# State-space token mixing, multi-head attention and a routed expert layer

A Trainium2 kernel in raw Bass, and a series of changes to it. Each change is traced through the code, then its result is given.

The kernel first runs a state-space stage over the sequence and writes its rows to DRAM, then processes the tokens in two halves of 2048. Each half is normalised in groups of four 128-token tiles, goes through 16 attention heads, and then through six routed and two shared experts, whose outputs Vector adds into `acc`. Tensor does the products and transposes into eight PSUM banks, Scalar rounds operands to their high parts, Vector and Pool form the low parts, and `three` combines them. Every engine runs its own instruction queue, and only semaphore counts, such as `o_done`, `o_added`, `xn_turned`, `x_hi` and `x_split`, order one queue against another. The last expert steps of a half also normalise the first group of the next half.

## The kernel

This version passes the check below. Parts that the changes do not touch are left out, as marked.

~~~python
from contextlib import ExitStack
import numpy as np
import concourse.bass as bass
from concourse import mybir
f32 = mybir.dt.float32
f32r = mybir.dt.float32r
ALU = mybir.AluOpType
ACT = mybir.ActivationFunctionType
AX = mybir.AxisListType.X
P = 128
HD, NS, SEQ, CH = 64, 64, 512, 64
QH, GH = 16, 4
NQ, NG = HD // QH, QH // GH
INV = 10
DBL = 8
XC = 2 ** DBL
D, NHEAD, DH = 512, 16, 128
KC = D // P
TOK = CH * HD
HALVES = 2
TH = TOK // HALVES
TG = 512
NTG, TPG = TH // TG, TG // P
NT = TH // P
T = HD
NEXP, TOPK, HID = 8, 6, 256
NSH = 2
HC = HID // P
ITEMS = NHEAD + TOPK + NSH
SCALE = float(DH) ** -0.5
MASKED = -1e30
EPS = 1e-5
WCOLS = 2 * KC * HID + HC * D
ACOLS = 3 * KC * DH + D
SCOLS = KC * HID + HC * D
class Steps:
    def __init__(self, names):
        self.at = {n: i + 1 for i, n in enumerate(names)}
        self.n = len(names)
    def after(self, q, *name):
        return q * self.n + self.at[name]
def ssm_steps():
    G = range(NG)
# ... lines 44 to 68 left out
def ssm_program(nc, ins, hbuf, m, s):
    PE, DV, AC = ssm_steps()
    SR = m["zmat"]
    ET = m["zmat_t"]
    lo, hi = slice(0, 64), slice(64, 128)
    def grp(g):
        return slice(g * GH, (g + 1) * GH)
    def bank_a(g):
        return m["bank"][g][:, :]
    def bank_b(g):
        return m["bank"][NG + g][:, :]
    def a4(g, cols):
        return bank_a(g)[:, 0:GH * cols].rearrange("p (h c) -> p h c", h=GH)
    def b4(g, cols):
        return bank_b(g)[:, 0:GH * cols].rearrange("p (h c) -> p h c", h=GH)
    def heads(q):
        return bass.ds(q * QH, QH)
    def half_dt(q, cols, count=QH, at=0):
        return m["hdt"][:, bass.ds(q * QH + at, count)].unsqueeze(2).to_broadcast([P, count, cols])
    def sync(e, after_first):
        e.dma_start(m["hdt"][:, :], ins["log_dt"].partition_broadcast(P)).then_inc(s["small_in"][0], 16)
        e.dma_start(m["b_all"][:, 0:HD], ins["b"]).then_inc(s["small_in"][1], 16)
        def load(q):
            for k, (dst, src) in enumerate(((m["a_all"], "a"), (m["at_all"], "at"), (m["c_all"], "c"))):
                e.dma_start(dst[:, heads(q), :], ins[src][:, heads(q), :]).then_inc(s["ssm_in"][k], 16)
# ... lines 94 to 113 left out
    def vector(e):
# ... lines 115 to 123 left out
        with e.Fori(0, NQ) as q:
# ... lines 125 to 141 left out
            for g in range(NG):
                e.wait_ge(s["act"], AC.after(q, "G", g))
                v.tensor_reduce(m["rowsum"][:, grp(g)], SR[:, grp(g), 0:128], axis=AX, op=ALU.add,
                                apply_absolute_value=True).then_inc(s["dve"], 1)
            e.wait_ge(s["norm_ready"], q + 1)
            v.reciprocal(m["alpha"][:, :], m["norm"][:, :]).then_inc(s["link"], 1)
            e.wait_ge(s["link"], links * q + 4)
            for g in range(NG):
# ... lines 150 to 171 left out
            def transposed(j, g):
                e.wait_ge(s["pe"], PE.after(q, "T", j, g))
                v.tensor_copy(ET[:, grp(g), :], b4(g, 128)).then_inc(s["dve"], 1)
# ... lines 175 to 198 left out
    def scalar(e, beside_inverse):
        c = nc.scalar
        e.wait_ge(s["small_in"][0], 16)
        c.activation(m["hdt"][:, :], m["hdt"][:, :], ACT.Exp).then_inc(s["link_a"], 1)
        e.wait_ge(s["link_a"], 1)
        c.activation(m["hdt"][:, :], m["hdt"][:, :], ACT.Copy, scale=0.5).then_inc(s["dt_ready"], 1)
        def rotate(z):
            c.activation(z[lo, :, 64:128], z[hi, :, 0:64], ACT.Copy, scale=-1.0)
            return c.activation(z[hi, :, 64:128], z[lo, :, 0:64], ACT.Copy)
        with e.Fori(0, NQ) as q:
            for g in range(NG):
                e.wait_ge(s["dve"], DV.after(q, "B", g))
                rotate(SR[:, grp(g), :]).then_inc(s["act"], 1)
            for g in range(NG):
                e.wait_ge(s["dve"], DV.after(q, "G", g))
                rotate(SR[:, grp(g), :]).then_inc(s["act"], 1)
            beside_inverse(q)
            for k in range(INV - 1):
                for g in range(NG):
                    e.wait_ge(s["dve"], DV.after(q, "S", k, g))
                    rotate(SR[:, grp(g), :]).then_inc(s["act"], 1)
            for g in range(NG):
                e.wait_ge(s["dve"], DV.after(q, "P", g))
                rotate(SR[:, grp(g), :]).then_inc(s["act"], 1)
            for j in range(DBL):
                n = 2 ** j
                for g in range(NG):
                    e.wait_ge(s["dve"], DV.after(q, "K", j, g))
                    rotate(SR[:, grp(g), :]).then_inc(s["act"], 1)
                    if n < 64:
                        c.activation(SR[:, grp(g), 128 + n:128 + 2 * n], a4(g, 128)[:, :, 64:64 + n],
                                     ACT.Copy).then_inc(s["act"], 1)
                    elif n == 64:
                        c.activation(m["xk"][:, grp(g), 0:n], SR[:, grp(g), 128:192], ACT.Copy)
                        c.activation(m["xk"][:, grp(g), n:2 * n], a4(g, 128)[:, :, 64:128], ACT.Copy).then_inc(s["act"], 1)
                    else:
                        c.activation(m["xk"][:, grp(g), n:2 * n], b4(g, n), ACT.Copy).then_inc(s["act"], 1)
            for g in range(NG):
                e.wait_ge(s["pe"], PE.after(q, "Y", g))
                c.activation(m["cy"][:, grp(g), 64:128], a4(g, 128)[:, :, 0:64], ACT.Copy).then_inc(s["act"], 1)
            e.wait_ge(s["outb_free"], q + 1)
            for g in range(NG):
                e.wait_ge(s["pe"], PE.after(q, "F", g))
                c.activation(m["outb"][:, g * GH + 2:g * GH + 4, :],
                             bank_b(g).rearrange("p (h c) -> p h c", h=2), ACT.Copy).then_inc(s["act"], 1)
    def gpsimd(e, beside_inverse):
        with e.Fori(0, NQ) as q:
# ... lines 246 to 249 left out
            beside_inverse(q)
    def tensor(e):
        mm = nc.tensor.matmul
        def s_and_third(h):
            return SR[:, h, :].rearrange("p (b c) -> p b c", b=3)[:, 0:3:2, :]
        with e.Fori(0, NQ) as q:
# ... lines 256 to 272 left out
            def transpose(j, g):
                if j == 0:
                    e.wait_ge(s["act"], AC.after(q, "P", g))
                else:
                    e.wait_ge(s["dve"], DV.after(q, "K", j - 1, g))
                    e.wait_ge(s["act"], AC.after(q, "X", j - 1, g))
                for i in range(GH):
                    last = nc.tensor.transpose(b4(g, 128)[:, i, :], SR[:, g * GH + i, 0:128], m["ident"][:, :])
                last.then_inc(s["pe"], 1)
# ... lines 282 to 291 left out
            for j in range(DBL):
                n = 2 ** j
                for g in range(NG):
                    e.wait_ge(s["dve"], DV.after(q, "b", g) if j == 0 else DV.after(q, "T", j, g))
                    for i in range(GH):
                        h = g * GH + i
# ... lines 298 to 307 left out
            for g in range(NG):
                e.wait_ge(s["act"], AC.after(q, "X", DBL - 1, g))
                for i in range(GH):
                    h = g * GH + i
                    last = mm(a4(g, 128)[:, i, :], SR[:, h, 0:128], m["cy"][:, h, :], start=True, stop=True)
                last.then_inc(s["pe"], 1)
            for g in range(NG):
                e.wait_ge(s["act"], AC.after(q, "Y", g))
                for i in range(GH):
                    h = g * GH + i
                    bank = bank_a(g) if i < 2 else bank_b(g)
                    last = mm(bank[:, (i % 2) * XC:(i % 2 + 1) * XC], m["cy"][:, h, :], m["xk"][:, h, :],
                              start=True, stop=True)
                last.then_inc(s["pe"], 1)
    return dict(sync=sync, store=store, vector=vector, scalar=scalar, gpsimd=gpsimd, tensor=tensor)
def token_program(nc, ins, hbuf, wscr, out, m, s):
    HU, VU = NHEAD * NTG, (TOPK + NSH) * NTG
    BQ, BK, BV, BS, BT, BY, BO0, BO1 = (m["bank"][i][:, :] for i in range(8))
    BO = [BO0, BO1, BT, BY]
    BL = [BO0, BO1]
    BR = [BT, BY]
    BG, BU = [BQ, BV], [BK, BS]
    def tile_cols(t):
        return slice(t * P, (t + 1) * P)
    def group_cols(tg):
        return slice(tg * TG, (tg + 1) * TG)
    def pairs(bank):
        return bank.rearrange("p (i c) -> p i c", i=TPG)
    def w_proj(k, which):
        return slice((which * KC + k) * DH, (which * KC + k + 1) * DH)
    W_OUT = slice(3 * KC * DH, ACOLS)
    def w_hid(k, which, j):
        at = (which * KC + k) * HID + j * P
        return slice(at, at + P)
    def w_down(j, shared):
        at = (1 if shared else 2) * KC * HID + j * D
        return slice(at, at + D)
    def three(out_ap, hi, lo, rhi, rlo, start, stop):
        nc.tensor.matmul(out_ap, hi, rhi, start=start, stop=False)
        nc.tensor.matmul(out_ap, hi, rlo, start=False, stop=False)
        return nc.tensor.matmul(out_ap, lo, rhi, start=False, stop=stop)
    def split_hi(dst, src):
        return nc.scalar.activation(dst, src, ACT.Copy)
    def split_lo(dst, src, hi):
        return nc.vector.tensor_tensor(dst, src, hi.bitcast(f32), ALU.subtract)
    def pieces(cols):
        step = -(-cols // 3 // P) * P
        return [(a, min(a + step, cols)) for a in range(0, cols, step)]
    def item_hi(e, n, par, cols, k):
        a, b = pieces(cols)[k]
        e.wait_ge(s["raw_loaded"], 16 * (n + 1))
        e.wait_ge(s["o_done"], 16 * (n - 1) + 1)
        nc.scalar.activation(m["whi"][:, par, a:b], m["raw"][:, a:b], ACT.Copy).then_inc(s["w_hi"], 1)
    def item_lo(e, n, par, cols, bias, between=()):
        for k, (a, b) in enumerate(pieces(cols)):
            e.wait_ge(s["w_hi"], 3 * n + k + 1)
            last = nc.gpsimd.tensor_tensor(m["wlo"][:, par, a:b], m["raw"][:, a:b],
                                           m["whi"][:, par, a:b].bitcast(f32), ALU.subtract)
            if bias and k == 2:
                last = nc.gpsimd.tensor_copy(m["ebias"][:, par, 0:bias], m["raw"][:, cols:cols + bias])
            if k < len(between):
                between[k]()
        last.then_inc(s["w_ready"], 1)
    def norm_group(hf, phase, tg):
        return (hf * 2 + phase) * NTG + tg
    def dve_stats(e, hf, phase, tg):
        v, g = nc.vector, norm_group(hf, phase, tg)
        if phase == 0:
            e.wait_ge(s["acc_loaded"][tg], 16 * (hf + 1))
        else:
            e.wait_ge(s["o_added"], 4 * (hf * (HU + VU) + HU - NTG + tg + 1) + 4)
        for i in range(TPG):
            last = v.bn_stats(m["stats"][:, i, :], m["acc"][:, tg * TPG + i, :])
        last.then_inc(s["ln_stats"], 1)
        e.wait_ge(s["ln_stats"], g + 1)
        e.sem_inc(s["turn_dve"], 1)
        for i in range(TPG):
            last = v.bn_aggr(m["mean_var"][:, i, :], m["stats"][:, i, :])
        last.then_inc(s["ln_aggr"], 1)
    def dve_normalise(e, hf, phase, tg, i):
        g = norm_group(hf, phase, tg)
        if i == 0:
            e.wait_ge(s["ln_rstd"], g + 1)
            e.sem_inc(s["turn_dve"], 1)
        e.wait_ge(s["xn_turned"], g * TPG + i + 1)
        e.sem_inc(s["turn_dve"], 1)
        nc.vector.tensor_scalar(m["xn"][:, i % 2, :], m["acc"][:, tg * TPG + i, :], m["mean_var"][:, i, 0:1],
                                m["rstd"][:, i:i + 1], ALU.subtract, ALU.mult).then_inc(s["xn_ready"], 1)
    def dve_norm(e, hf, phase, tg, i):
        tile = norm_group(hf, phase, tg) * TPG + i
        e.wait_ge(s["x_hi"], tile + 1)
        cols = tile_cols(tg * TPG + i)
        split_lo(m["xlo"][:, :, cols], pairs(BL[i % 2]), m["xhi"][:, :, cols]).then_inc(s["x_split"], 1)
    def dve_norm_alone(e, hf, phase, tg):
        dve_normalise(e, hf, phase, tg, 0)
        if phase == 1:
            dve_gate(e, hf, tg - 1)
        for i in range(TPG):
            if i + 1 < TPG:
                dve_normalise(e, hf, phase, tg, i + 1)
            dve_norm(e, hf, phase, tg, i)
    def dve_gate(e, hf, tg):
        e.wait_ge(s["gate_turned"], hf * NTG + tg + 1)
        nc.vector.tensor_tensor(m["gate"][:, tg * TPG:(tg + 1) * TPG, :],
                                BO1[:, 0:TPG * NEXP].rearrange("p (t x) -> p t x", t=TPG),
                                m["bg"][:, :].unsqueeze(1).to_broadcast([P, TPG, NEXP]), ALU.add).then_inc(s["gate_read"], 1)
    def pool_norm(e, hf, phase, tg):
        p, g = nc.gpsimd, norm_group(hf, phase, tg)
        e.wait_ge(s["ln_aggr"], g + 1)
        e.sem_inc(s["turn_pool"], 1)
        p.tensor_scalar(m["var_eps"][:, :], m["mean_var"][:, :, 1], EPS, None, ALU.add).then_inc(s["ln_eps"], 1)
        e.wait_ge(s["ln_eps"], g + 1)
        p.tensor_tensor(m["rstd"][:, :], m["var_eps"][:, :], m["neg_half"][:, :], ALU.pow).then_inc(s["ln_rstd"], 1)
    def act_norm(e, hf, phase, tg, i):
        e.wait_ge(s["xn_turned"], norm_group(hf, phase, tg) * TPG + i + 3)
        split_hi(m["xhi"][:, :, tile_cols(tg * TPG + i)], pairs(BL[i % 2])).then_inc(s["x_hi"], 1)
    def pe_norm(e, hf, phase, tg, i):
        tile = norm_group(hf, phase, tg) * TPG + i
        e.wait_ge(s["xn_ready"], tile + 1)
        e.wait_ge(s["x_split"], tile + 1)
        for k in range(KC):
            last = nc.tensor.transpose(pairs(BL[i % 2])[:, k, :], m["xn"][:, i % 2, tile_cols(k)], m["ident"][:, :])
        last.then_inc(s["xn_turned"], 1)
    def pe_gate(e, hf, tg):
        e.wait_ge(s["x_split"], (norm_group(hf, 1, tg) + 1) * TPG + 2)
        for k in range(KC):
            last = three(BO0[0:NEXP, :], m["wg_hi"][:, k, :], m["wg_lo"][:, k, :], m["xhi"][:, k, group_cols(tg)],
                         m["xlo"][:, k, group_cols(tg)], k == 0, k == KC - 1)
        last.then_inc(s["gate_done"], 1)
    def act_gate(e, hf, tg):
        e.wait_ge(s["gate_done"], hf * NTG + tg + 1)
        nc.scalar.activation(m["gate_t"][0:NEXP, :], BO0[0:NEXP, :], ACT.Copy).then_inc(s["gate_copied"], 1)
    def pe_turn_gate(e, hf, tg):
        e.wait_ge(s["gate_copied"], hf * NTG + tg + 1)
        e.sem_inc(s["turn_pe"], 1)
        for i in range(TPG):
            last = nc.tensor.transpose(BO1[:, i * NEXP:(i + 1) * NEXP], m["gate_t"][0:NEXP, tile_cols(i)],
                                       m["ident"][0:NEXP, 0:NEXP])
        last.then_inc(s["gate_turned"], 1)
    def norms_beside(step):
        inside = {("start", 0): (0, 1), ("first", 0): (0, 2), ("first", 1): (0, 3)}
        inside.update({("last", 5 + tg): (1, tg) for tg in range(3)})
# ... lines 450 to 452 left out
    def pe_project(e, which, bank, free, done, u, n, hf, tg, par):
        if which == 1:
            e.wait_ge(s["w_ready"], n + 1)
            e.wait_ge(s["x_split"], hf * 2 * NT + (tg + 1) * TPG + 2)
        e.wait_ge(free, u + 1)
        for k in range(KC):
# ... lines 459 to 475 left out
    def pe_turn_p(e, u, w):
        e.wait_ge(s["p_ready"], u + 1)
        e.wait_ge(s["o_added"], 4 * w + 3)
        for i in range(TPG):
            last = nc.tensor.transpose(BT[:, tile_cols(i)], m["prob"][:, i, :], m["ident"][:, :])
        last.then_inc(s["p_turned"], 1)
    def pe_mix(e, u, w):
        e.wait_ge(s["pt_ready"], u + 1)
        e.wait_ge(s["v_ready"], u + 2)
        e.wait_ge(s["o_added"], 4 * w + 4)
        for i in range(TPG):
            c = tile_cols(i)
            last = nc.tensor.matmul(BY[:, c], m["v"][:, c], m["pt"][:, c], start=True, stop=True)
        last.then_inc(s["y_done"], 1)
    def pe_out(e, u, w, par):
        e.wait_ge(s["y_split"], u + 1)
        for i in range(TPG):
            e.wait_ge(s["o_added"], 4 * w + i + 1)
            c = tile_cols(i)
            three(BO[i], m["yhi"][:, c], m["ylo"][:, c], m["whi"][:, par, W_OUT], m["wlo"][:, par, W_OUT],
                  True, True).then_inc(s["o_done"], 1)
    def over_heads(hf, step):
        step("start", 0, 0)
        for k in range(2 * NTG):
# ... lines 500 to 503 left out
    def pe_attention(e, hf):
        def step(where, pair, k):
            first, last = where == "start", where == "last" and k == 2 * NTG - 1
            beside, _ = norms_beside((where, k))
            at = pair * 2 * NTG + k
            u, w = hf * HU + at, hf * (HU + VU) + at
            par, nxt, npar, ntg = k // NTG, u + 1, (k + 1) // NTG % 2, (k + 1) % NTG
            nn = hf * ITEMS + pair * 2 + (k + 1) // NTG
            if first:
                nxt, npar, ntg, nn = u, 0, 0, hf * ITEMS
            gates = beside[1] - 1 if beside and beside[0] == 1 and beside[1] else None
            if not last:
                pe_project(e, 1, BK, s["k_ready"], s["k_done"], nxt, nn, hf, ntg, npar)
            if not first:
                pe_turn_p(e, u, w)
            if gates is not None:
                pe_gate(e, hf, gates)
            if not last:
                pe_project(e, 0, BQ, s["q_ready"], s["q_done"], nxt, nn, hf, ntg, npar)
            if gates is not None:
                pe_turn_gate(e, hf, gates)
            if not first:
                pe_mix(e, u, w)
            if not last:
                pe_scores(e, nxt)
            if gates is not None:
                e.wait_ge(s["gate_read"], hf * NTG + gates + 1)
            if beside:
                pe_norm(e, hf, *beside, 0)
                pe_norm(e, hf, *beside, 1)
            if not last:
                pe_project(e, 2, BV, s["v_ready"], s["v_done"], nxt, nn, hf, ntg, npar)
            if beside:
                pe_norm(e, hf, *beside, 2)
                pe_norm(e, hf, *beside, 3)
                e.wait_ge(s["x_split"], (norm_group(hf, *beside) + 1) * TPG + 2)
            if not first:
                pe_out(e, u, w, par)
            if not last:
                pe_turn_v(e, nxt)
        units = over_heads(hf, step)
        next(units)
        with e.Fori(1, NHEAD // 2 - 1) as pair:
            for k in range(2 * NTG):
                step("", pair, k)
        for _ in units:
            pass
    def act_attention(e, hf):
        def step(where, pair, k):
            first, last = where == "start", where == "last" and k == 2 * NTG - 1
            beside, _ = norms_beside((where, k))
            u = hf * HU + pair * 2 * NTG + k
            nxt = u if first else u + 1
            gates = beside[1] - 1 if beside and beside[0] == 1 and beside[1] else None
            if not first:
                e.wait_ge(s["p_turned"], u + 1)
                nc.scalar.activation(m["pt"][:, :], BT, ACT.Copy).then_inc(s["pt_ready"], 1)
            if gates is not None:
                act_gate(e, hf, gates)
            if not first and k % NTG < 3:
                cols = WCOLS if where == "last" and k >= NTG else ACOLS
                item_hi(e, hf * ITEMS + pair * 2 + k // NTG + 1, (k // NTG + 1) % 2, cols, k % NTG)
            if not last:
                e.wait_ge(s["q_done"], nxt + 1)
                nc.scalar.activation(m["qt"][:, :], BQ, ACT.Copy).then_inc(s["q_ready"], 1)
            if not first:
                e.wait_ge(s["y_done"], u + 1)
                split_hi(m["yhi"][:, :], BY).then_inc(s["y_hi"], 1)
            if beside:
                act_norm(e, hf, *beside, 0)
                act_norm(e, hf, *beside, 1)
            if not last:
                e.wait_ge(s["row_sub"], nxt + 1)
                nc.scalar.activation(m["sm"][:, :, :], m["sm"][:, :, :], ACT.Exp).then_inc(s["p_exp"], 1)
                e.wait_ge(s["v_done"], nxt + 1)
                nc.scalar.activation(m["vt"][:, :], BV, ACT.Copy).then_inc(s["vt_copied"], 1)
            if beside:
                act_norm(e, hf, *beside, 2)
                act_norm(e, hf, *beside, 3)
        units = over_heads(hf, step)
        next(units)
        with e.Fori(1, NHEAD // 2 - 1) as pair:
            for k in range(2 * NTG):
                step("", pair, k)
        for _ in units:
            pass
    def add_output(e, w, tg, i):
        t = tg * TPG + i
        e.wait_ge(s["o_done"], 4 * w + i + 2)
        nc.vector.tensor_tensor(m["acc"][:, t, :], m["acc"][:, t, :], BO[i], ALU.add).then_inc(s["o_added"], 1)
    def dve_attention(e, hf):
        v = nc.vector
        rows = (slice(0, T), slice(T, P))
        def step(where, pair, k):
            first, last = where == "start", where == "last" and k == 2 * NTG - 1
            beside, after = norms_beside((where, k))
# ... lines 600 to 611 left out
            if not first:
                e.wait_ge(s["y_hi"], u + 1)
                split_lo(m["ylo"][:, :], BY, m["yhi"][:, :]).then_inc(s["y_split"], 1)
            if not last:
                e.wait_ge(s["s_done"], nxt + 1)
# ... lines 617 to 663 left out
    RT = NT // 2
    def dve_route(e, hf, part):
        tiles = slice(part * RT, (part + 1) * RT)
        v = nc.vector
        made = [0]
        def link(op):
            made[0] += 1
            op.then_inc(s["route"], 1)
            e.wait_ge(s["route"], (hf * 2 + part) * ROUTE_END + made[0])
        e.wait_ge(s["gate_read"], hf * NTG + 2 * (part + 1))
        gate = m["gate"][:, tiles, :]
        by_e = gate.unsqueeze(3).to_broadcast([P, RT, NEXP, NEXP])
        by_j = gate.unsqueeze(2).to_broadcast([P, RT, NEXP, NEXP])
        link(v.tensor_tensor(m["before"][:, :, :, :], by_j, by_e, ALU.is_gt))
        link(v.tensor_tensor(m["ties"][:, :, :, :], by_j, by_e, ALU.is_equal))
        link(v.tensor_tensor(m["ties"][:, :, :, :], m["ties"][:, :, :, :],
                             m["tri"][:, :, :].unsqueeze(1).to_broadcast([P, RT, NEXP, NEXP]), ALU.mult))
        link(v.tensor_tensor(m["before"][:, :, :, :], m["before"][:, :, :, :], m["ties"][:, :, :, :], ALU.add))
        link(v.tensor_reduce(m["keep"][:, tiles, :], m["before"][:, :, :, :], axis=AX, op=ALU.add))
        link(v.tensor_scalar(m["keep"][:, tiles, :], m["keep"][:, tiles, :], TOPK - 0.5, None, ALU.is_lt))
        link(v.tensor_reduce(m["gmax"][:, tiles], gate, axis=AX, op=ALU.max))
        link(v.tensor_tensor(gate, gate, m["gmax"][:, tiles].unsqueeze(2).to_broadcast([P, RT, NEXP]), ALU.subtract))
        e.wait_ge(s["gate_exp"], hf * 2 + part + 1)
        link(v.tensor_tensor(gate, gate, m["keep"][:, tiles, :], ALU.mult))
        link(v.tensor_reduce(m["gmax"][:, tiles], gate, axis=AX, op=ALU.add))
        link(v.reciprocal(m["gmax"][:, tiles], m["gmax"][:, tiles]))
        link(v.tensor_tensor(m["w8"][:, tiles, 0:TOPK], gate[:, :, 0:TOPK],
                             m["gmax"][:, tiles].unsqueeze(2).to_broadcast([P, RT, TOPK]), ALU.mult))
        link(v.tensor_copy(m["w8hi"][:, tiles, :], m["w8"][:, tiles, :]))
        e.wait_ge(s["w_turned"], hf * NTG + 2 * part + 1)
        link(v.tensor_copy(m["ws"][:, :, 0:NEXP], m["w8hi"][:, tiles, :].bitcast(f32)))
        link(v.tensor_tensor(m["ws"][:, :, 32:32 + NEXP], m["w8"][:, tiles, :], m["w8hi"][:, tiles, :].bitcast(f32), ALU.subtract))
        link(v.tensor_copy(m["ws"][:, :, 64:64 + NEXP], m["w8hi"][:, tiles, :].bitcast(f32)))
        link(v.tensor_copy(m["ws"][:, :, 96:96 + NEXP], m["w8"][:, tiles, :]))
        assert made[0] == ROUTE_END
    ROUTE_SUB, ROUTE_END = 8, 17
# ... lines 700 to 709 left out
    def pe_turn_weights(e, hf, part):
        e.wait_ge(s["route"], (hf * 2 + part + 1) * ROUTE_END)
        for tg in (2 * part, 2 * part + 1):
# ... lines 713 to 718 left out
            last.then_inc(s["w_turned"], 1)
    def pe_hidden(e, v, r, n, hf, tg, par, shared, chunks=range(HC)):
        e.wait_ge(s["w_ready"], n + 1)
        e.wait_ge(s["x_split"], hf * 2 * NT + NT + (tg + 1) * TPG + 2)
        for j in chunks:
            for which, bank, done in ((0, BG[j], s["g_done"]), (1, BU[j], s["u_done"])):
                if which and shared:
                    continue
                if which:
                    e.wait_ge(s["u_used"], 2 * r + j + 1)
                else:
                    e.wait_ge(s["g_used"], 2 * v + j + 1)
                for k in range(KC):
                    c = w_hid(k, which, j)
                    last = three(bank, m["whi"][:, par, c], m["wlo"][:, par, c], m["xhi"][:, k, group_cols(tg)],
                                 m["xlo"][:, k, group_cols(tg)], k == 0, k == KC - 1)
                last.then_inc(done, 1)
    def pe_down(e, v, w, k8, par, shared, bias=False):
        slot = k8 % 2
        e.wait_ge(s["hid_split"], 2 * v + 4)
        for i in range(TPG):
            e.wait_ge(s["o_added"], 4 * w + i + 1)
            c = tile_cols(i)
            if bias:
                nc.tensor.matmul(BO[i], m["w3t"][:, tile_cols(k8 % NTG * TPG + i)], m["bd3"][:, :], start=True, stop=False)
            for j in range(HC):
                d = w_down(j, shared)
                last = three(BO[i], m["hhi"][:, slot, j, c], m["hlo"][:, slot, j, c], m["whi"][:, par, d],
                             m["wlo"][:, par, d], j == 0 and not bias, j == HC - 1)
            last.then_inc(s["o_done"], 1)
    def pe_first_norm(e, hf, w):
        e.wait_ge(s["o_added"], 4 * w + 2)
        e.sem_inc(s["turn_pe"], 1)
        for i in range(TPG):
            pe_norm(e, hf, 0, 0, i)
        e.wait_ge(s["x_split"], (norm_group(hf, 0, 0) + 1) * TPG + 2)
        e.sem_inc(s["turn_pe"], 1)
    def act_first_norm(e, hf):
        for i in range(TPG):
            act_norm(e, hf, 0, 0, i)
    def pe_experts(e, hf):
        v0, w0, r0, n0 = hf * VU, hf * (HU + VU) + HU, hf * TOPK * NTG, hf * ITEMS + NHEAD
        def step(at, item, k, shared, next_shared, last=False):
            if not last:
                pe_hidden(e, v0 + at + 1, r0 + at + 1, n0 + item + (1 if k % NTG == NTG - 1 else 0), hf,
                          (k + 1) % NTG, (k + 1) // NTG % 2, next_shared)
            else:
                pe_first_norm(e, hf + 1, w0 + at)
            pe_down(e, v0 + at, w0 + at, k, k // NTG, shared, bias=shared and k >= NTG)
        with e.Fori(0, 2) as pair:
            for k in range(8):
                step(pair * 8 + k, pair * 2 + k // NTG, k, False, False)
        for k in range(8):
            step(16 + k, 4 + k // NTG, k, False, k == 7)
        for k in range(8):
            step(24 + k, 6 + k // NTG, k, True, True, last=k == 7)
    def act_experts(e, hf):
        v0, r0, n0 = hf * VU, hf * TOPK * NTG, hf * ITEMS + NHEAD
        def hidden(at, k, shared):
            silu(at, k)
            split(at, k, shared)
        def silu(at, k):
            par, v = k // NTG, v0 + at
            for j in range(HC):
                e.wait_ge(s["g_done"], 2 * v + j + 1)
                e.wait_ge(s["hid_split"], 2 * v + j + 1)
                nc.scalar.activation(m["sg"][:, j, :], BG[j], ACT.Silu,
                                     bias=m["ebias"][:, par, j:j + 1]).then_inc(s["g_used"], 1)
        def split(at, k, shared):
            slot, v, r = k % 2, v0 + at, r0 + at
            for j in range(HC):
                if shared:
                    e.wait_ge(s["g_used"], 2 * v + j + 3)
                else:
                    e.wait_ge(s["hd_ready"], 2 * r + j + 5)
                split_hi(m["hhi"][:, slot, j, :], m["sg"][:, j, :]).then_inc(s["hid_hi"], 1)
        def step(at, item, k, next_shared, cols, last=False):
            if not last:
                hidden(at + 1, (k + 1) % 8, next_shared)
            else:
                act_first_norm(e, hf + 1)
            if k % NTG < 3:
                item_hi(e, n0 + item + 1, (k // NTG + 1) % 2, cols, k % NTG)
        silu(0, 0)
        for tg in (2, 3):
            act_weights(e, hf, tg)
        split(0, 0, False)
        with e.Fori(0, 2) as pair:
            for k in range(8):
                step(pair * 8 + k, pair * 2 + k // NTG, k, False, WCOLS)
        for k in range(8):
            step(16 + k, 4 + k // NTG, k, k == 7, WCOLS if k < NTG else SCOLS)
        for k in range(8):
            step(24 + k, 6 + k // NTG, k, True, SCOLS if k < NTG else ACOLS, last=k == 7)
    def dve_experts(e, hf):
        vec = nc.vector
        v0, w0, r0 = hf * VU, hf * (HU + VU) + HU, hf * TOPK * NTG
        def hidden(at, half_at, k, shared):
            par, slot = k // NTG, k % 2
            v, r = v0 + at, r0 + at
            for j in range(HC if not shared else 0):
                e.wait_ge(s["g_used"], 2 * v + j + 3)
                e.wait_ge(s["u_done"], 2 * r + j + 1)
                vec.scalar_tensor_tensor(m["sg"][:, j, :], BU[j], m["ebias"][:, par, HC + j:HC + j + 1],
                                         m["sg"][:, j, :], ALU.add, ALU.mult).then_inc(s["u_used"], 1)
                e.wait_ge(s["u_used"], 2 * r + j + 3)
                e.wait_ge(s["wb_loaded"][slot], 16 * (hf * (TOPK * NTG // 2) + half_at + 1))
                vec.tensor_tensor(m["sg"][:, j, :], m["sg"][:, j, :], m["wb"][:, slot, :], ALU.mult).then_inc(s["hd_ready"], 1)
            for j in range(HC):
                e.wait_ge(s["hid_hi"], 2 * v + j + 1)
                split_lo(m["hlo"][:, slot, j, :], m["sg"][:, j, :], m["hhi"][:, slot, j, :]).then_inc(s["hid_split"], 1)
        def step(at, half_next, k, next_shared, before_last=False, last=False):
            if not last:
                hidden(at + 1, half_next, (k + 1) % 8, next_shared)
            else:
                dve_norm_alone(e, hf + 1, 0, 0)
            if before_last:
                dve_stats(e, hf + 1, 0, 0)
            for i in range(TPG):
                add_output(e, w0 + at, k % NTG, i)
        hidden(0, 0, 0, False)
        with e.Fori(0, 2) as pair:
            for k in range(8):
                step(pair * 8 + k, pair * 4 + (k + 1) // 2, k, False)
        for k in range(8):
            step(16 + k, 8 + (k + 1) // 2, k, k == 7)
        for k in range(8):
            step(24 + k, None, k, True, before_last=k == 6, last=k == 7)
    def load_item(e, n, src, cols):
        e.wait_ge(s["w_ready"], n)
        e.dma_start(m["raw"][:, 0:cols], src).then_inc(s["raw_loaded"], 16)
    def load_acc(e, half, tg):
        t0 = half * NT + tg * TPG
        e.dma_start(m["acc"][:, tg * TPG:(tg + 1) * TPG, :],
                    tokens(hbuf)[:, t0:t0 + TPG, :]).then_inc(s["acc_loaded"][tg], 16)
    def tokens(dram):
        return dram.rearrange("c h l -> (c h) l").rearrange("(t p) l -> p t l", p=P)
    def sync(e):
        for half in range(HALVES):
            n0 = half * ITEMS
            if half == 0:
                for tg in range(NTG):
                    load_acc(e, 0, tg)
            with e.Fori(1, NHEAD) as head:
                load_item(e, n0 + head, ins["wattn"][bass.ds(head, 1), :, :].squeeze(0), ACOLS)
            load_item(e, n0 + NHEAD, ins["wexp"][0], WCOLS + 2 * HC)
            for tg in range(NTG):
                e.wait_ge(s["wt_ready"], half * NTG + tg + 1)
# ... lines 867 to 884 left out
            def store_group(tg):
                w = half * (HU + VU) + HU + VU - NTG + tg
                e.wait_ge(s["o_added"], 4 * (w + 1) + 4)
                e.dma_start(tokens(out)[:, half * NT + tg * TPG:half * NT + (tg + 1) * TPG, :],
                            m["acc"][:, tg * TPG:(tg + 1) * TPG, :]).then_inc(s["out_stored"][tg], 16)
# ... lines 890 to 897 left out
            next_group(NTG - 1)
        e.wait_ge(s["raw_loaded"], 16 * (HALVES * ITEMS + 1))
        e.wait_ge(s["acc_loaded"][0], 16 * (HALVES + 1))
    def vector(e):
        dve_stats(e, 0, 0, 0)
        dve_norm_alone(e, 0, 0, 0)
        with e.Fori(0, HALVES) as hf:
            dve_stats(e, hf, 0, 1)
            dve_attention(e, hf)
            dve_route(e, hf, 0)
            dve_norm_alone(e, hf, 1, NTG - 1)
            dve_gate(e, hf, NTG - 1)
            dve_route(e, hf, 1)
            dve_experts(e, hf)
    def scalar(e):
        act_first_norm(e, 0)
        with e.Fori(0, HALVES) as hf:
            act_attention(e, hf)
            act_gate(e, hf, NTG - 2)
            act_gate_exp(e, hf, 0)
            for i in range(TPG):
                act_norm(e, hf, 1, NTG - 1, i)
            act_gate(e, hf, NTG - 1)
            for tg in (0, 1):
                act_weights(e, hf, tg)
            act_gate_exp(e, hf, 1)
            act_experts(e, hf)
    def tensor(e):
        for i in range(TPG):
            pe_norm(e, 0, 0, 0, i)
        with e.Fori(0, HALVES) as hf:
            pe_attention(e, hf)
            first = hf * VU, hf * TOPK * NTG, hf * ITEMS + NHEAD, hf, 0, 0, False
            e.wait_ge(s["o_added"], 4 * (hf * (HU + VU) + HU) + 2)
            pe_gate(e, hf, NTG - 2)
            pe_hidden(e, *first, chunks=[0])
# ... lines 934 to 945 left out
    def gpsimd(e):
        pool_norm(e, 0, 0, 0)
        with e.Fori(0, HALVES) as hf:
            n0 = hf * ITEMS
            for tg in range(1, 3):
                pool_norm(e, hf, 0, tg)
            item_lo(e, n0 + 1, 1, ACOLS, 0, between=[lambda: pool_norm(e, hf, 0, 3)])
            item_lo(e, n0 + 2, 0, ACOLS, 0)
            with e.Fori(1, NHEAD // 2 - 1) as pair:
                for k in range(2):
                    item_lo(e, n0 + pair * 2 + k + 1, (k + 1) % 2, ACOLS, 0)
            item_lo(e, n0 + NHEAD - 1, 1, ACOLS, 0)
            item_lo(e, n0 + NHEAD, 0, WCOLS, 2 * HC,
                    between=[lambda tg=tg: pool_norm(e, hf, 1, tg) for tg in range(2)])
            pool_norm(e, hf, 1, 2)
            pool_norm(e, hf, 1, 3)
            with e.Fori(0, 2) as pair:
                for k in range(2):
                    item_lo(e, n0 + NHEAD + pair * 2 + k + 1, (k + 1) % 2, WCOLS, 2 * HC)
            item_lo(e, n0 + NHEAD + TOPK - 1, 1, WCOLS, 2 * HC)
            for k in range(2):
                item_lo(e, n0 + NHEAD + TOPK + k, k, SCOLS, HC)
            item_lo(e, n0 + ITEMS, 0, ACOLS, 0)
            pool_norm(e, hf + 1, 0, 0)
    def first_item_hi(e, q):
        e.wait_ge(s["raw_loaded"], 16)
        part = bass.ds(q * (ACOLS // NQ), ACOLS // NQ)
        nc.scalar.activation(m["whi"][:, 0, part], m["raw"][:, part], ACT.Copy).then_inc(s["first_hi"], 1)
    def first_item_lo(e, q):
        part = bass.ds(q * (ACOLS // NQ), ACOLS // NQ)
        e.wait_ge(s["first_hi"], q + 1)
        nc.gpsimd.tensor_tensor(m["wlo"][:, 0, part], m["raw"][:, part], m["whi"][:, 0, part].bitcast(f32),
                                ALU.subtract).then_inc(s["first_lo"], 1)
    return dict(sync=sync, vector=vector, scalar=scalar, tensor=tensor, gpsimd=gpsimd,
                first_item_hi=first_item_hi, first_item_lo=first_item_lo)
def program(nc, ins, out):
    hbuf = nc.dram_tensor("hidden_rows", [CH, HD, SEQ], f32, kind="Internal").ap()
    wscr = nc.dram_tensor("routed_weights", [HALVES, NEXP, TH], f32, kind="Internal").ap()
    buffers, sems = {}, {}
    with ExitStack() as ctx:
        buffers.update({n: ctx.enter_context(nc.sbuf_tensor(n, shape, dt)) for n, shape, dt in (
            ("whi", [P, 2, WCOLS], f32r), ("wlo", [P, 2, WCOLS], f32r), ("raw", [P, WCOLS + 2 * HC], f32),
            ("ebias", [P, 2, 2 * HC], f32), ("xn", [P, 2, D], f32),
            ("ident", [P, P], f32), ("mask", [P, T], f32), ("tri", [P, NEXP, NEXP], f32),
            ("neg_half", [P, TPG], f32), ("sign", [P, 1], f32),
# ... lines 991 to 999 left out
        ctx.enter_context(nc.sbuf_tensor("arena", [P, size // 4], f32))
# ... lines 1001 to 1019 left out
        buffers["bank"] = [ctx.enter_context(nc.psum_tensor(f"bank{i}", [P, 512], f32)) for i in range(8)]
        sems.update({n: ctx.enter_context(nc.semaphore(n)) for n in (
# ... lines 1022 to 1030 left out
        for n, k in (("small_in", 2), ("ssm_in", 3), ("rows_out", 2 * NG), ("acc_loaded", NTG), ("out_stored", NTG),
                     ("w_out", NTG), ("wb_loaded", 2), ("bd_part", 3)):
            sems[n] = [ctx.enter_context(nc.semaphore(f"{n}{i}")) for i in range(k)]
# ... lines 1034 to 1038 left out
        def _(e):
            ssm["sync"](e, lambda: e.dma_start(m["raw"][:, 0:ACOLS], ins["wattn"][0]).then_inc(s["raw_loaded"], 16))
            e.dma_start(m["wg_raw"][:, :, :], ins["wg"]).then_inc(s["wg_loaded"], 16)
            e.dma_start(m["bg"][:, :], ins["bg"].partition_broadcast(P)).then_inc(s["bg_loaded"], 16)
            e.wait_ge(s["zeroed"], 4)
            for k in range(3):
                e.dma_start(m["xn"][32 * k:32 * k + TOPK + 1, 0, :], ins["bdown"]).then_inc(s["bd_part"][k], 16)
            e.sem_inc(s["outb_free"], 1)
            ssm["store"](e)
            tok["sync"](e)
        @block.gpsimd
        def _(e):
            p = nc.gpsimd
            p.memset(m["ident"][:, :], 0.0).then_inc(s["zeroed"], 1)
            p.memset(m["mask"][:, :], 0.0).then_inc(s["zeroed"], 1)
            p.memset(m["tri"][:, :, :], 1.0).then_inc(s["zeroed"], 1)
            p.memset(m["xn"][:, 0, :], 0.0).then_inc(s["zeroed"], 1)
            p.memset(m["w8"][:, :, :], 0.0).then_inc(s["zeroed"], 1)
            e.wait_ge(s["zeroed"], 5)
# ... lines 1058 to 1089 left out
        def _(e):
# ... lines 1091 to 1098 left out
            nc.scalar.activation(m["bd3"][0:64, :], m["xn"][0:64, 0, :], ACT.Copy)
            nc.scalar.activation(m["bd_tmp"][64:128, :], m["xn"][64:128, 0, :], ACT.Copy).then_inc(s["bd_hi"], 1)
            tok["scalar"](e)
        @block.tensor
# ... lines 1103 to 1111 left out
def kernel(x, L0_tok_A, L0_tok_B, L0_tok_log_dt, L0_attn_Wq, L0_attn_Wk, L0_attn_Wv, L0_attn_Wo, L0_ffn_Wg,
# ... lines 1113 to 1116 left out
    def proj(w):
        return np.asarray(w).reshape(NHEAD, DH, KC, P).transpose(0, 3, 2, 1).reshape(NHEAD, P, KC * DH)
    def up(w):
        return np.asarray(w).reshape(-1, KC, P, HID).transpose(0, 2, 1, 3).reshape(-1, P, KC * HID)
    def down(w):
        return np.asarray(w).reshape(-1, HC, P, D).transpose(0, 2, 1, 3).reshape(-1, P, HC * D)
    def bias(b):
        return np.asarray(b).reshape(-1, HC, P).transpose(0, 2, 1)
# ... lines 1125 to 1143 left out
    ins = {n: nc.dram_tensor(f"in_{n}", v.shape, mybir.dt.from_np(v.dtype), kind="ExternalInput").ap()
           for n, v in arrays.items()}
    out = nc.dram_tensor("out", [CH, HD, D], f32, kind="ExternalOutput").ap()
# ... lines 1147 to 1150 left out
~~~

## The check

Each version is built for the chip and then run in the instruction-level simulator with its race detector on. The run must end, and the outputs must be finite and agree with the reference within bounds. A version can fail by a data race (a PSUM bank conflict among them), a semaphore race, a deadlock, NaN or inf, wrong values, a read of memory that it has not written, or a refusal by the build. The simulator fills memory that was never written with NaN and refuses most reads of bytes that still belong to an earlier tile.

## Change 1, to the kernel above

~~~diff
--- before.py
+++ after.py
@@ -324,7 +324,6 @@
     HU, VU = NHEAD * NTG, (TOPK + NSH) * NTG
     BQ, BK, BV, BS, BT, BY, BO0, BO1 = (m["bank"][i][:, :] for i in range(8))
     BO = [BO0, BO1, BT, BY]
-    BL = [BO0, BO1]
     BR = [BT, BY]
     BG, BU = [BQ, BV], [BK, BS]
     def tile_cols(t):
@@ -370,6 +369,10 @@
         last.then_inc(s["w_ready"], 1)
     def norm_group(hf, phase, tg):
         return (hf * 2 + phase) * NTG + tg
+    def norm_bank(phase, tg, i):
+        if (phase, tg) == (0, 0):
+            return BU[i % 2]
+        return ([BO0, BO1, BO0, BO1] if (phase, tg) == (1, NTG - 1) else [BO0, BO1, BQ, BS])[i]
     def dve_stats(e, hf, phase, tg):
         v, g = nc.vector, norm_group(hf, phase, tg)
         if phase == 0:
@@ -397,7 +400,7 @@
         tile = norm_group(hf, phase, tg) * TPG + i
         e.wait_ge(s["x_hi"], tile + 1)
         cols = tile_cols(tg * TPG + i)
-        split_lo(m["xlo"][:, :, cols], pairs(BL[i % 2]), m["xhi"][:, :, cols]).then_inc(s["x_split"], 1)
+        split_lo(m["xlo"][:, :, cols], pairs(norm_bank(phase, tg, i)), m["xhi"][:, :, cols]).then_inc(s["x_split"], 1)
     def dve_norm_alone(e, hf, phase, tg):
         dve_normalise(e, hf, phase, tg, 0)
         if phase == 1:
@@ -420,13 +423,13 @@
         p.tensor_tensor(m["rstd"][:, :], m["var_eps"][:, :], m["neg_half"][:, :], ALU.pow).then_inc(s["ln_rstd"], 1)
     def act_norm(e, hf, phase, tg, i):
         e.wait_ge(s["xn_turned"], norm_group(hf, phase, tg) * TPG + i + 3)
-        split_hi(m["xhi"][:, :, tile_cols(tg * TPG + i)], pairs(BL[i % 2])).then_inc(s["x_hi"], 1)
+        split_hi(m["xhi"][:, :, tile_cols(tg * TPG + i)], pairs(norm_bank(phase, tg, i))).then_inc(s["x_hi"], 1)
     def pe_norm(e, hf, phase, tg, i):
         tile = norm_group(hf, phase, tg) * TPG + i
         e.wait_ge(s["xn_ready"], tile + 1)
         e.wait_ge(s["x_split"], tile + 1)
         for k in range(KC):
-            last = nc.tensor.transpose(pairs(BL[i % 2])[:, k, :], m["xn"][:, i % 2, tile_cols(k)], m["ident"][:, :])
+            last = nc.tensor.transpose(pairs(norm_bank(phase, tg, i))[:, k, :], m["xn"][:, i % 2, tile_cols(k)], m["ident"][:, :])
         last.then_inc(s["xn_turned"], 1)
     def pe_gate(e, hf, tg):
         e.wait_ge(s["x_split"], (norm_group(hf, 1, tg) + 1) * TPG + 2)
@@ -536,7 +539,7 @@
             if beside:
                 pe_norm(e, hf, *beside, 2)
                 pe_norm(e, hf, *beside, 3)
-                e.wait_ge(s["x_split"], (norm_group(hf, *beside) + 1) * TPG + 2)
+                e.wait_ge(s["x_split"], norm_group(hf, *beside) * TPG + 4)
             if not first:
                 pe_out(e, u, w, par)
             if not last:
@@ -746,32 +749,26 @@
                 last = three(BO[i], m["hhi"][:, slot, j, c], m["hlo"][:, slot, j, c], m["whi"][:, par, d],
                              m["wlo"][:, par, d], j == 0 and not bias, j == HC - 1)
             last.then_inc(s["o_done"], 1)
-    def pe_first_norm(e, hf, w):
-        e.wait_ge(s["o_added"], 4 * w + 2)
-        e.sem_inc(s["turn_pe"], 1)
-        for i in range(TPG):
-            pe_norm(e, hf, 0, 0, i)
-        e.wait_ge(s["x_split"], (norm_group(hf, 0, 0) + 1) * TPG + 2)
-        e.sem_inc(s["turn_pe"], 1)
-    def act_first_norm(e, hf):
-        for i in range(TPG):
-            act_norm(e, hf, 0, 0, i)
     def pe_experts(e, hf):
         v0, w0, r0, n0 = hf * VU, hf * (HU + VU) + HU, hf * TOPK * NTG, hf * ITEMS + NHEAD
-        def step(at, item, k, shared, next_shared, last=False):
+        def step(at, item, k, shared, next_shared, norm=False, last=False):
             if not last:
                 pe_hidden(e, v0 + at + 1, r0 + at + 1, n0 + item + (1 if k % NTG == NTG - 1 else 0), hf,
                           (k + 1) % NTG, (k + 1) // NTG % 2, next_shared)
-            else:
-                pe_first_norm(e, hf + 1, w0 + at)
+            if norm:
+                pe_norm(e, hf + 1, 0, 0, 0)
+                pe_norm(e, hf + 1, 0, 0, 1)
             pe_down(e, v0 + at, w0 + at, k, k // NTG, shared, bias=shared and k >= NTG)
+            if norm:
+                pe_norm(e, hf + 1, 0, 0, 2)
+                pe_norm(e, hf + 1, 0, 0, 3)
         with e.Fori(0, 2) as pair:
             for k in range(8):
                 step(pair * 8 + k, pair * 2 + k // NTG, k, False, False)
         for k in range(8):
             step(16 + k, 4 + k // NTG, k, False, k == 7)
         for k in range(8):
-            step(24 + k, 6 + k // NTG, k, True, True, last=k == 7)
+            step(24 + k, 6 + k // NTG, k, True, True, norm=k == 6, last=k == 7)
     def act_experts(e, hf):
         v0, r0, n0 = hf * VU, hf * TOPK * NTG, hf * ITEMS + NHEAD
         def hidden(at, k, shared):
@@ -792,11 +789,12 @@
                 else:
                     e.wait_ge(s["hd_ready"], 2 * r + j + 5)
                 split_hi(m["hhi"][:, slot, j, :], m["sg"][:, j, :]).then_inc(s["hid_hi"], 1)
-        def step(at, item, k, next_shared, cols, last=False):
+        def step(at, item, k, next_shared, cols, norm=False, last=False):
             if not last:
                 hidden(at + 1, (k + 1) % 8, next_shared)
-            else:
-                act_first_norm(e, hf + 1)
+            if norm:
+                for i in range(TPG):
+                    act_norm(e, hf + 1, 0, 0, i)
             if k % NTG < 3:
                 item_hi(e, n0 + item + 1, (k // NTG + 1) % 2, cols, k % NTG)
         silu(0, 0)
@@ -809,7 +807,7 @@
         for k in range(8):
             step(16 + k, 4 + k // NTG, k, k == 7, WCOLS if k < NTG else SCOLS)
         for k in range(8):
-            step(24 + k, 6 + k // NTG, k, True, SCOLS if k < NTG else ACOLS, last=k == 7)
+            step(24 + k, 6 + k // NTG, k, True, SCOLS if k < NTG else ACOLS, norm=k == 6, last=k == 7)
     def dve_experts(e, hf):
         vec = nc.vector
         v0, w0, r0 = hf * VU, hf * (HU + VU) + HU, hf * TOPK * NTG
@@ -910,7 +908,8 @@
             dve_route(e, hf, 1)
             dve_experts(e, hf)
     def scalar(e):
-        act_first_norm(e, 0)
+        for i in range(TPG):
+            act_norm(e, 0, 0, 0, i)
         with e.Fori(0, HALVES) as hf:
             act_attention(e, hf)
             act_gate(e, hf, NTG - 2)
@@ -965,8 +964,8 @@
             item_lo(e, n0 + NHEAD + TOPK - 1, 1, WCOLS, 2 * HC)
             for k in range(2):
                 item_lo(e, n0 + NHEAD + TOPK + k, k, SCOLS, HC)
-            item_lo(e, n0 + ITEMS, 0, ACOLS, 0)
-            pool_norm(e, hf + 1, 0, 0)
+            item_lo(e, n0 + ITEMS, 0, ACOLS, 0,
+                    between=[lambda: None, lambda: pool_norm(e, hf + 1, 0, 0)])
     def first_item_hi(e, q):
         e.wait_ge(s["raw_loaded"], 16)
         part = bass.ds(q * (ACOLS // NQ), ACOLS // NQ)
~~~

This change selects normalisation banks through norm_bank, shortens an x_split wait in pe_attention, and moves the next half's first normalisation earlier in the Tensor, Scalar and Pool expert programs. Two things are to be checked: whether BQ and BS are free whenever tiles 2 and 3 use them, and whether the xn_ready counts pe_norm awaits in pe_experts are reachable before that step's pe_down.

Beside attention, tiles 2 and 3 go to BQ and BS. Scalar copies BQ to `qt` ahead of `act_norm` 0 in its strict FIFO queue (the Trainium skill, "PSUM — Partial Sum Buffer"). `dve_norm` 0 awaits that `x_hi`, and `pe_norm` 2 awaits the resulting `x_split`. The shortened wait, group * 4 + 4, counts the splits of tiles 0 and 1, whose BO0 and BO1 `pe_out` overwrites. The reads of BS stand in lines left out, but no wait here asks for a higher count than before, so this place stops no queue.

With hf = 0, expert step 6 has w = 94. Tensor calls `pe_norm(e, hf + 1, 0, 0, 0)` before `pe_down`, and it waits for `xn_ready` 33. Only `dve_normalise` raises that, and Vector still calls it from `dve_norm_alone` in step 7, after step 6's four `add_output` calls.

The first of those waits for `o_done` 4 * 94 + 0 + 2 = 378. Unit 93's last output brings 377, and 378 belongs to the `pe_down` queued behind `pe_norm`. Tensor waits for Vector and Vector for Tensor, so the run cannot end.

Verdict: it deadlocks.

Result: the version deadlocked.

~~~text
DeadlockException: Deadlock detected!
simulate(): machine quiescent with 8 timeline(s) still parked — deadlock:
  Core 0: PE waits for DVE, DVE waits for PE.
  The program has branches, so an instruction said to be still to come may never run.
  Core 0: PE is stuck at I-12948 (EventSemaphore, just before kernel.py:432): xn_ready (Sem131) is 32 and must be >= 33. DVE I-1597 (TensorScalarPtr, kernel.py:397) adds 1 on each pass of its loop, and DVE is stuck in that loop at I-4466; 31 more instructions would add to it.
  Core 0: DVE is stuck at I-4466 (TensorTensor, kernel.py:596): o_done (Sem164) is 377 and must be >= 378. PE I-7843 (Matmult, kernel.py:347) adds 1 on each pass of its loop, and PE is stuck in that loop at I-12948; 191 more instructions would add to it.
[cut]
~~~

## Change 2, to the kernel above

This one passes the check and is taken as given; later changes start from it.

~~~diff
--- before.py
+++ after.py
@@ -370,6 +370,10 @@
         last.then_inc(s["w_ready"], 1)
     def norm_group(hf, phase, tg):
         return (hf * 2 + phase) * NTG + tg
+    def norm_bank(phase, tg, i):
+        if (phase, tg) == (0, 0):
+            return BU[i % 2]
+        return ([BO0, BO1, BO0, BO1] if (phase, tg) == (1, NTG - 1) else [BO0, BO1, BQ, BS])[i]
     def dve_stats(e, hf, phase, tg):
         v, g = nc.vector, norm_group(hf, phase, tg)
         if phase == 0:
@@ -397,7 +401,7 @@
         tile = norm_group(hf, phase, tg) * TPG + i
         e.wait_ge(s["x_hi"], tile + 1)
         cols = tile_cols(tg * TPG + i)
-        split_lo(m["xlo"][:, :, cols], pairs(BL[i % 2]), m["xhi"][:, :, cols]).then_inc(s["x_split"], 1)
+        split_lo(m["xlo"][:, :, cols], pairs(norm_bank(phase, tg, i)), m["xhi"][:, :, cols]).then_inc(s["x_split"], 1)
     def dve_norm_alone(e, hf, phase, tg):
         dve_normalise(e, hf, phase, tg, 0)
         if phase == 1:
@@ -420,13 +424,13 @@
         p.tensor_tensor(m["rstd"][:, :], m["var_eps"][:, :], m["neg_half"][:, :], ALU.pow).then_inc(s["ln_rstd"], 1)
     def act_norm(e, hf, phase, tg, i):
         e.wait_ge(s["xn_turned"], norm_group(hf, phase, tg) * TPG + i + 3)
-        split_hi(m["xhi"][:, :, tile_cols(tg * TPG + i)], pairs(BL[i % 2])).then_inc(s["x_hi"], 1)
+        split_hi(m["xhi"][:, :, tile_cols(tg * TPG + i)], pairs(norm_bank(phase, tg, i))).then_inc(s["x_hi"], 1)
     def pe_norm(e, hf, phase, tg, i):
         tile = norm_group(hf, phase, tg) * TPG + i
         e.wait_ge(s["xn_ready"], tile + 1)
         e.wait_ge(s["x_split"], tile + 1)
         for k in range(KC):
-            last = nc.tensor.transpose(pairs(BL[i % 2])[:, k, :], m["xn"][:, i % 2, tile_cols(k)], m["ident"][:, :])
+            last = nc.tensor.transpose(pairs(norm_bank(phase, tg, i))[:, k, :], m["xn"][:, i % 2, tile_cols(k)], m["ident"][:, :])
         last.then_inc(s["xn_turned"], 1)
     def pe_gate(e, hf, tg):
         e.wait_ge(s["x_split"], (norm_group(hf, 1, tg) + 1) * TPG + 2)
~~~

## Change 3, on top of change 2

~~~diff
--- before.py
+++ after.py
@@ -324,7 +324,6 @@
     HU, VU = NHEAD * NTG, (TOPK + NSH) * NTG
     BQ, BK, BV, BS, BT, BY, BO0, BO1 = (m["bank"][i][:, :] for i in range(8))
     BO = [BO0, BO1, BT, BY]
-    BL = [BO0, BO1]
     BR = [BT, BY]
     BG, BU = [BQ, BV], [BK, BS]
     def tile_cols(t):
@@ -371,9 +370,7 @@
     def norm_group(hf, phase, tg):
         return (hf * 2 + phase) * NTG + tg
     def norm_bank(phase, tg, i):
-        if (phase, tg) == (0, 0):
-            return BU[i % 2]
-        return ([BO0, BO1, BO0, BO1] if (phase, tg) == (1, NTG - 1) else [BO0, BO1, BQ, BS])[i]
+        return (BU if (phase, tg) == (0, 0) else [BO0, BO1])[i % 2]
     def dve_stats(e, hf, phase, tg):
         v, g = nc.vector, norm_group(hf, phase, tg)
         if phase == 0:
@@ -750,32 +747,26 @@
                 last = three(BO[i], m["hhi"][:, slot, j, c], m["hlo"][:, slot, j, c], m["whi"][:, par, d],
                              m["wlo"][:, par, d], j == 0 and not bias, j == HC - 1)
             last.then_inc(s["o_done"], 1)
-    def pe_first_norm(e, hf, w):
-        e.wait_ge(s["o_added"], 4 * w + 2)
-        e.sem_inc(s["turn_pe"], 1)
-        for i in range(TPG):
-            pe_norm(e, hf, 0, 0, i)
-        e.wait_ge(s["x_split"], (norm_group(hf, 0, 0) + 1) * TPG + 2)
-        e.sem_inc(s["turn_pe"], 1)
-    def act_first_norm(e, hf):
-        for i in range(TPG):
-            act_norm(e, hf, 0, 0, i)
     def pe_experts(e, hf):
         v0, w0, r0, n0 = hf * VU, hf * (HU + VU) + HU, hf * TOPK * NTG, hf * ITEMS + NHEAD
-        def step(at, item, k, shared, next_shared, last=False):
+        def step(at, item, k, shared, next_shared, norm=False, last=False):
             if not last:
                 pe_hidden(e, v0 + at + 1, r0 + at + 1, n0 + item + (1 if k % NTG == NTG - 1 else 0), hf,
                           (k + 1) % NTG, (k + 1) // NTG % 2, next_shared)
-            else:
-                pe_first_norm(e, hf + 1, w0 + at)
+            if norm:
+                pe_norm(e, hf + 1, 0, 0, 0)
+                pe_norm(e, hf + 1, 0, 0, 1)
             pe_down(e, v0 + at, w0 + at, k, k // NTG, shared, bias=shared and k >= NTG)
+            if norm:
+                pe_norm(e, hf + 1, 0, 0, 2)
+                pe_norm(e, hf + 1, 0, 0, 3)
         with e.Fori(0, 2) as pair:
             for k in range(8):
                 step(pair * 8 + k, pair * 2 + k // NTG, k, False, False)
         for k in range(8):
             step(16 + k, 4 + k // NTG, k, False, k == 7)
         for k in range(8):
-            step(24 + k, 6 + k // NTG, k, True, True, last=k == 7)
+            step(24 + k, 6 + k // NTG, k, True, True, norm=k == 6, last=k == 7)
     def act_experts(e, hf):
         v0, r0, n0 = hf * VU, hf * TOPK * NTG, hf * ITEMS + NHEAD
         def hidden(at, k, shared):
@@ -796,11 +787,12 @@
                 else:
                     e.wait_ge(s["hd_ready"], 2 * r + j + 5)
                 split_hi(m["hhi"][:, slot, j, :], m["sg"][:, j, :]).then_inc(s["hid_hi"], 1)
-        def step(at, item, k, next_shared, cols, last=False):
+        def step(at, item, k, next_shared, cols, norm=False, last=False):
             if not last:
                 hidden(at + 1, (k + 1) % 8, next_shared)
-            else:
-                act_first_norm(e, hf + 1)
+            if norm:
+                for i in range(TPG):
+                    act_norm(e, hf + 1, 0, 0, i)
             if k % NTG < 3:
                 item_hi(e, n0 + item + 1, (k // NTG + 1) % 2, cols, k % NTG)
         silu(0, 0)
@@ -813,7 +805,7 @@
         for k in range(8):
             step(16 + k, 4 + k // NTG, k, k == 7, WCOLS if k < NTG else SCOLS)
         for k in range(8):
-            step(24 + k, 6 + k // NTG, k, True, SCOLS if k < NTG else ACOLS, last=k == 7)
+            step(24 + k, 6 + k // NTG, k, True, SCOLS if k < NTG else ACOLS, norm=k == 6, last=k == 7)
     def dve_experts(e, hf):
         vec = nc.vector
         v0, w0, r0 = hf * VU, hf * (HU + VU) + HU, hf * TOPK * NTG
@@ -831,15 +823,22 @@
             for j in range(HC):
                 e.wait_ge(s["hid_hi"], 2 * v + j + 1)
                 split_lo(m["hlo"][:, slot, j, :], m["sg"][:, j, :], m["hhi"][:, slot, j, :]).then_inc(s["hid_split"], 1)
-        def step(at, half_next, k, next_shared, before_last=False, last=False):
+        def step(at, half_next, k, next_shared, stats=False, norm=False, last=False):
             if not last:
                 hidden(at + 1, half_next, (k + 1) % 8, next_shared)
-            else:
-                dve_norm_alone(e, hf + 1, 0, 0)
-            if before_last:
-                dve_stats(e, hf + 1, 0, 0)
+            if norm:
+                for i in range(2):
+                    dve_normalise(e, hf + 1, 0, 0, i)
+                for i in range(2):
+                    dve_norm(e, hf + 1, 0, 0, i)
+                    dve_normalise(e, hf + 1, 0, 0, i + 2)
             for i in range(TPG):
                 add_output(e, w0 + at, k % NTG, i)
+            if norm:
+                for i in range(2, 4):
+                    dve_norm(e, hf + 1, 0, 0, i)
+            if stats:
+                dve_stats(e, hf + 1, 0, 0)
         hidden(0, 0, 0, False)
         with e.Fori(0, 2) as pair:
             for k in range(8):
@@ -847,7 +846,7 @@
         for k in range(8):
             step(16 + k, 8 + (k + 1) // 2, k, k == 7)
         for k in range(8):
-            step(24 + k, None, k, True, before_last=k == 6, last=k == 7)
+            step(24 + k, None, k, True, stats=k == 5, norm=k == 6, last=k == 7)
     def load_item(e, n, src, cols):
         e.wait_ge(s["w_ready"], n)
         e.dma_start(m["raw"][:, 0:cols], src).then_inc(s["raw_loaded"], 16)
@@ -914,7 +913,8 @@
             dve_route(e, hf, 1)
             dve_experts(e, hf)
     def scalar(e):
-        act_first_norm(e, 0)
+        for i in range(TPG):
+            act_norm(e, 0, 0, 0, i)
         with e.Fori(0, HALVES) as hf:
             act_attention(e, hf)
             act_gate(e, hf, NTG - 2)
~~~

This change limits norm_bank to BU for the first group and BO0/BO1 otherwise, and moves the next half's first normalisation into expert step 6 on the Tensor, Scalar and Vector engines. Two things are to be checked: whether BK and BS are idle when pe_norm writes them there, and whether pool_norm can raise ln_rstd without w_hi increments that act_experts issues after its act_norm calls.

In step 6 `pe_norm` writes BU[i % 2], which is BK or BS. Units 24 to 31 are shared, and `if which and shared: continue` keeps `pe_hidden` out of BU for them. Unit 23 is the last to fill these banks. Vector reads it in `scalar_tensor_tensor`, then waits on its own `u_used`, and only later raises the `xn_ready` that `pe_norm` awaits. Both banks are idle there.

With hf = 0, Pool runs `item_lo(e, n0 + ITEMS, 0, ACOLS, 0)` before `pool_norm`. Its three pieces of item 24 wait for `w_hi` 73, 74 and 75. Scalar issues the matching `item_hi` pieces in steps 4, 5 and 6, and in step 6 the piece stands after four `act_norm` calls. So `w_hi` stays at 74 while Scalar is in `act_norm`.

The first `act_norm` waits for `xn_turned` 35 from `pe_norm`. That waits for `xn_ready` 33 from `dve_normalise`. That waits for `ln_rstd` 9 from `pool_norm`. That is queued behind the piece needing `w_hi` 75, which Scalar issues after `act_norm`. The circle of four engines is closed.

Verdict: it deadlocks.

Result: the version deadlocked.

~~~text
DeadlockException: Deadlock detected!
simulate(): machine quiescent with 7 timeline(s) still parked — deadlock:
  Core 0: ACT waits for PE, PE waits for DVE, DVE waits for PL, PL waits for ACT.
  The program has branches, so an instruction said to be still to come may never run.
  Core 0: ACT is stuck at I-6406 (Activation, kernel.py:349): xn_turned (Sem132) is 34 and must be >= 35. PE I-7683 (Matmult, kernel.py:430) adds 1 on each pass of its loop, and PE is stuck in that loop at I-12954; 31 more instructions would add to it.
  Core 0: PE is stuck at I-12954 (EventSemaphore, just before kernel.py:430): xn_ready (Sem131) is 32 and must be >= 33. DVE I-1597 (TensorScalarPtr, kernel.py:395) adds 1 on each pass of its loop, and DVE is stuck in that loop at I-4460; 31 more instructions would add to it.
[cut]
~~~

## Change 4, on top of change 2

~~~diff
--- before.py
+++ after.py
@@ -324,7 +324,6 @@
     HU, VU = NHEAD * NTG, (TOPK + NSH) * NTG
     BQ, BK, BV, BS, BT, BY, BO0, BO1 = (m["bank"][i][:, :] for i in range(8))
     BO = [BO0, BO1, BT, BY]
-    BL = [BO0, BO1]
     BR = [BT, BY]
     BG, BU = [BQ, BV], [BK, BS]
     def tile_cols(t):
@@ -371,9 +370,7 @@
     def norm_group(hf, phase, tg):
         return (hf * 2 + phase) * NTG + tg
     def norm_bank(phase, tg, i):
-        if (phase, tg) == (0, 0):
-            return BU[i % 2]
-        return ([BO0, BO1, BO0, BO1] if (phase, tg) == (1, NTG - 1) else [BO0, BO1, BQ, BS])[i]
+        return (BU if (phase, tg) == (0, 0) else [BO0, BO1])[i % 2]
     def dve_stats(e, hf, phase, tg):
         v, g = nc.vector, norm_group(hf, phase, tg)
         if phase == 0:
@@ -750,32 +747,26 @@
                 last = three(BO[i], m["hhi"][:, slot, j, c], m["hlo"][:, slot, j, c], m["whi"][:, par, d],
                              m["wlo"][:, par, d], j == 0 and not bias, j == HC - 1)
             last.then_inc(s["o_done"], 1)
-    def pe_first_norm(e, hf, w):
-        e.wait_ge(s["o_added"], 4 * w + 2)
-        e.sem_inc(s["turn_pe"], 1)
-        for i in range(TPG):
-            pe_norm(e, hf, 0, 0, i)
-        e.wait_ge(s["x_split"], (norm_group(hf, 0, 0) + 1) * TPG + 2)
-        e.sem_inc(s["turn_pe"], 1)
-    def act_first_norm(e, hf):
-        for i in range(TPG):
-            act_norm(e, hf, 0, 0, i)
     def pe_experts(e, hf):
         v0, w0, r0, n0 = hf * VU, hf * (HU + VU) + HU, hf * TOPK * NTG, hf * ITEMS + NHEAD
-        def step(at, item, k, shared, next_shared, last=False):
+        def step(at, item, k, shared, next_shared, norm=False, last=False):
             if not last:
                 pe_hidden(e, v0 + at + 1, r0 + at + 1, n0 + item + (1 if k % NTG == NTG - 1 else 0), hf,
                           (k + 1) % NTG, (k + 1) // NTG % 2, next_shared)
-            else:
-                pe_first_norm(e, hf + 1, w0 + at)
+            if norm:
+                pe_norm(e, hf + 1, 0, 0, 0)
+                pe_norm(e, hf + 1, 0, 0, 1)
             pe_down(e, v0 + at, w0 + at, k, k // NTG, shared, bias=shared and k >= NTG)
+            if norm:
+                pe_norm(e, hf + 1, 0, 0, 2)
+                pe_norm(e, hf + 1, 0, 0, 3)
         with e.Fori(0, 2) as pair:
             for k in range(8):
                 step(pair * 8 + k, pair * 2 + k // NTG, k, False, False)
         for k in range(8):
             step(16 + k, 4 + k // NTG, k, False, k == 7)
         for k in range(8):
-            step(24 + k, 6 + k // NTG, k, True, True, last=k == 7)
+            step(24 + k, 6 + k // NTG, k, True, True, norm=k == 6, last=k == 7)
     def act_experts(e, hf):
         v0, r0, n0 = hf * VU, hf * TOPK * NTG, hf * ITEMS + NHEAD
         def hidden(at, k, shared):
@@ -796,11 +787,12 @@
                 else:
                     e.wait_ge(s["hd_ready"], 2 * r + j + 5)
                 split_hi(m["hhi"][:, slot, j, :], m["sg"][:, j, :]).then_inc(s["hid_hi"], 1)
-        def step(at, item, k, next_shared, cols, last=False):
+        def step(at, item, k, next_shared, cols, norm=False, last=False):
             if not last:
                 hidden(at + 1, (k + 1) % 8, next_shared)
-            else:
-                act_first_norm(e, hf + 1)
+            if norm:
+                for i in range(TPG):
+                    act_norm(e, hf + 1, 0, 0, i)
             if k % NTG < 3:
                 item_hi(e, n0 + item + 1, (k // NTG + 1) % 2, cols, k % NTG)
         silu(0, 0)
@@ -813,7 +805,7 @@
         for k in range(8):
             step(16 + k, 4 + k // NTG, k, k == 7, WCOLS if k < NTG else SCOLS)
         for k in range(8):
-            step(24 + k, 6 + k // NTG, k, True, SCOLS if k < NTG else ACOLS, last=k == 7)
+            step(24 + k, 6 + k // NTG, k, True, SCOLS if k < NTG else ACOLS, norm=k == 6, last=k == 7)
     def dve_experts(e, hf):
         vec = nc.vector
         v0, w0, r0 = hf * VU, hf * (HU + VU) + HU, hf * TOPK * NTG
@@ -831,15 +823,22 @@
             for j in range(HC):
                 e.wait_ge(s["hid_hi"], 2 * v + j + 1)
                 split_lo(m["hlo"][:, slot, j, :], m["sg"][:, j, :], m["hhi"][:, slot, j, :]).then_inc(s["hid_split"], 1)
-        def step(at, half_next, k, next_shared, before_last=False, last=False):
+        def step(at, half_next, k, next_shared, stats=False, norm=False, last=False):
             if not last:
                 hidden(at + 1, half_next, (k + 1) % 8, next_shared)
-            else:
-                dve_norm_alone(e, hf + 1, 0, 0)
-            if before_last:
-                dve_stats(e, hf + 1, 0, 0)
+            if norm:
+                for i in range(2):
+                    dve_normalise(e, hf + 1, 0, 0, i)
+                for i in range(2):
+                    dve_norm(e, hf + 1, 0, 0, i)
+                    dve_normalise(e, hf + 1, 0, 0, i + 2)
             for i in range(TPG):
                 add_output(e, w0 + at, k % NTG, i)
+            if norm:
+                for i in range(2, 4):
+                    dve_norm(e, hf + 1, 0, 0, i)
+            if stats:
+                dve_stats(e, hf + 1, 0, 0)
         hidden(0, 0, 0, False)
         with e.Fori(0, 2) as pair:
             for k in range(8):
@@ -847,7 +846,7 @@
         for k in range(8):
             step(16 + k, 8 + (k + 1) // 2, k, k == 7)
         for k in range(8):
-            step(24 + k, None, k, True, before_last=k == 6, last=k == 7)
+            step(24 + k, None, k, True, stats=k == 5, norm=k == 6, last=k == 7)
     def load_item(e, n, src, cols):
         e.wait_ge(s["w_ready"], n)
         e.dma_start(m["raw"][:, 0:cols], src).then_inc(s["raw_loaded"], 16)
@@ -914,7 +913,8 @@
             dve_route(e, hf, 1)
             dve_experts(e, hf)
     def scalar(e):
-        act_first_norm(e, 0)
+        for i in range(TPG):
+            act_norm(e, 0, 0, 0, i)
         with e.Fori(0, HALVES) as hf:
             act_attention(e, hf)
             act_gate(e, hf, NTG - 2)
@@ -969,8 +969,8 @@
             item_lo(e, n0 + NHEAD + TOPK - 1, 1, WCOLS, 2 * HC)
             for k in range(2):
                 item_lo(e, n0 + NHEAD + TOPK + k, k, SCOLS, HC)
-            item_lo(e, n0 + ITEMS, 0, ACOLS, 0)
-            pool_norm(e, hf + 1, 0, 0)
+            item_lo(e, n0 + ITEMS, 0, ACOLS, 0,
+                    between=[lambda: None, lambda: pool_norm(e, hf + 1, 0, 0)])
     def first_item_hi(e, q):
         e.wait_ge(s["raw_loaded"], 16)
         part = bass.ds(q * (ACOLS // NQ), ACOLS // NQ)
~~~

This change simplifies norm_bank, moves the next half's first normalisation into expert step 6 on the Tensor, Scalar and Vector engines, and runs its pool_norm inside the last item_lo. Two things are to be checked: whether ln_rstd depends only on w_hi pieces issued before act_experts reaches act_norm, and whether BK and BS are free for pe_norm without the former o_added wait.

With hf = 0, `pool_norm(e, hf + 1, 0, 0)` runs after piece 1 of item 24, which waits for `w_hi` 3 * 24 + 2 = 74. Scalar issues that item's pieces in steps 4, 5 and 6, so 73 and 74 precede the `act_norm` calls and only 75 follows. `dve_stats` closes step 5 and gives `ln_aggr` 9, hence `ln_rstd` 9. Tiles 0 and 1 pass from `dve_normalise` through `pe_norm` and `act_norm` to `dve_norm`. Vector normalises tiles 2 and 3 before `add_output`, and Tensor transposes them after `pe_down`, so neither blocks the other.

These tiles use BK and BS. Units 24 to 31 are shared, and `if which and shared: continue` skips BU. Vector read unit 23's values and waited on its own `u_used` before raising the `xn_ready` that `pe_norm` awaits. The next half's `pe_project` into BK waits for `x_split` 38, all four splits, and Tensor's later writes follow in program order. `pe_down` keeps its own `o_added` waits for the output banks, so the removed wait guarded nothing here.

Verdict: it passes the check.

Result: the version passed the check.
